# A change to a kernel

A Trainium2 kernel in raw Bass. Each change is traced through the code before it is run; then its result is given, and at the end why.

## The inputs

The reference program's inputs, by name, type and shape:

~~~text
x: float32 [16, 128, 256]
ctx_1024: float32 [16, 128, 256]
L0_attn_Wq: float32 [256, 1024]
L0_attn_Wk: float32 [256, 1024]
L0_attn_Wv: float32 [256, 1024]
L0_attn_Wg: float32 [256, 1024]
L0_attn_Wo: float32 [1024, 256]
L0_xattn_W: float32 [256, 256]
L0_ffn_gate_w: float32 [8, 256]
L0_ffn_down_w: float32 [8, 64, 256]
L0_ffn_down_b: float32 [8, 64]
L0_ffn_up_w: float32 [8, 256, 64]
L0_ffn_up_b: float32 [8, 256]
~~~

## The kernel

This version passes the check below. Parts that the changes do not touch are left out, as marked.

~~~python
from contextlib import ExitStack
import numpy as np
import concourse.bass as bass
from concourse import mybir
P = 128
F32 = mybir.dt.float32
F32R = mybir.dt.float32r
U32 = mybir.dt.uint32
ALU = mybir.AluOpType
ACT = mybir.ActivationFunctionType
AX = mybir.AxisListType.X
LN_EPS = 1e-5
NORM_EPS = 1e-12
TOPW_EPS = 1e-8
LEVELS = 7
BLOCK = 32
OUTER = LEVELS - 1
INNER = 5
KEEPS = INNER
CARRIES = OUTER - 1
def shape_constants(sequences):
    ident = np.eye(P, dtype=np.float32)
    s = np.arange(P)[:, None] % BLOCK
    t = np.arange(BLOCK)[None, :]
# ... lines 25 to 31 stand in the diff
    B, T, D = x.shape
    H = wq.shape[1] // P
    KC = D // P
    GB = 4
    NG = B // GB
    N = GB * T
    U = NG * H
    E = gateT.shape[1]
    BN = expert.shape[0] // E
    TOP_K = 2
    assert T == P and D == 256 and N == 512 and E == 8 and TOP_K * BN == P and H == 8
    with ExitStack() as stack:
        def sb(name, shape, dt=F32):
            return stack.enter_context(nc.sbuf_tensor(name, shape, dt))
        def bank(name):
            return stack.enter_context(nc.psum_tensor(name, [P, 512], F32))
        def sem(name):
            return stack.enter_context(nc.semaphore(name))
# ... lines 50 to 52 left out
        wo_sb = sb("wo_sb", [P, H, D])
        xw_sb = sb("xw_sb", [P, KC, D])
        gate_sb = sb("gate_sb", [P, KC, E])
        upb_sb = sb("upb_sb", [P, D])
        ident = sb("ident", [P, P])
        N_IN = GB * BLOCK
        owned = sb("owned", [P, INNER, N_IN])
        lanes = sb("lanes", [P, 2])
# ... lines 61 to 64 left out
        x_buf = sb("x_buf", [P, 2, GB, D])
        ctx_sb = sb("ctx_sb", [P, GB, D])
# ... lines 67 to 71 left out
        xn = sb("xn", [P, GB, D])
# ... lines 73 to 81 left out
        blocks = sb("blocks", [P, GB, BLOCK])
# ... lines 83 to 85 left out
        x_mid = sb("x_mid", [P, GB, D])
# ... lines 87 to 90 left out
        hidden = probs
# ... lines 92 to 96 left out
        gated = sb("gated", [P, KC, GB, E])
        logits = sb("logits", [P, GB, E])
        gate_max = sb("gate_max", [P, GB])
        gate_exp = sb("gate_exp", [P, GB, E])
        gate_sum = sb("gate_sum", [P, GB])
        top_val = sb("top_val", [P, GB, 8])
        top_idx = sb("top_idx", [P, GB, 8], U32)
        row_idx = sb("row_idx", [P, GB], U32)
        top_sum = sb("top_sum", [P, GB])
        top_w = sb("top_w", [P, GB, TOP_K])
        weight_k = sb("weight_k", [P, GB, TOP_K])
        weight_e = sb("weight_e", [P, GB])
        weight_col = sb("weight_col", [P, GB])
        sel = sb("sel", [P, GB, 2 * D + 1])
# ... lines 111 to 118 left out
        AT_NEAR, AT_FAR, AT_NORM = 0, 2 * BLOCK, 6 * BLOCK
        HALF = BLOCK // 2
# ... lines 121 to 128 left out
        g_mm, q_mm, k_mm, v_mm, norm_mm, level_mm, o_mm, oT_mm, wo_mm, tail_mm = (
            sem(n) for n in ("g_mm", "q_mm", "k_mm", "v_mm", "norm_mm", "level_mm", "o_mm", "oT_mm", "wo_mm",
                             "tail_mm"))
# ... lines 132 to 144 left out
        small, idx_set, weight_e_set, up_set, out_set = (
            sem(n) for n in ("small", "idx_set", "weight_e_set", "up_set", "out_set"))
        pool_mm = sem("pool_mm")
        half_mm, half_out, half_row, half_rstd = (
            (sem(n + "0"), sem(n + "1")) for n in ("half_mm", "half_out", "half_row", "half_rstd"))
        def tail_slot(n, place):
# ... lines 151 to 159 left out
            if place == "S" and h == 0 and 2 <= i < NG:
# ... lines 161 to 165 left out
            if place == "B" and h == 3 and i + 1 < NG:
# ... lines 167 to 171 left out
            if place == "B" and h == 7 and 0 <= t < NG - 2:
                found = [("downT", t, 0), ("downT", t, 1)]
            if place == "B" and h == 0 and 2 <= i < NG:
                found = [("up", i - 2, 0), ("up", i - 2, 1)]
            return found
        def fill_order():
# ... lines 178 to 191 left out
            t = NG - 1
            order.extend([("oT", U - 2), ("o", U - 1), ("downT", t - 1, 0), ("downT", t - 1, 1), ("oT", U - 1),
                          ("hid", t - 1, 0), ("up", t - 1, 0), ("up", t - 1, 1), ("gate", t, 0), ("gate", t, 1),
# ... lines 195 to 202 left out
        def freed_by(name):
            kind, n = name[0], name[1]
# ... lines 205 to 231 left out
        hidden_third = states[:, KC].rearrange("p (b t) -> p b t", b=GB)
        def up_home(b):
            if b == GB - 1:
                return ring_of(("gate", NG - 1, 1))[:, 0:D]
            return half_bank[b // 2][0][:, D * (b % 2):D * (b % 2) + D]
# ... lines 237 to 267 left out
        def _(sp):
# ... lines 269 to 276 left out
            def store(t, z):
                sp.wait_ge(out_set, 2 * t + z + 1)
                b = GB * t + 2 * z
                rows = x_mid if t < NG - 1 else last_rows
                sp.dma_start(out[b:b + 2].rearrange("b t d -> t b d"), rows[:, 2 * z:2 * z + 2]).then_inc(out_free, 16)
# ... lines 282 to 287 left out
            for dst, src in ((owned, owned_c), (lanes, lanes_c)):
                sp.dma_start(dst[:], src).then_inc(c_in, 16)
            sp.dma_start(wo_sb[:], wo.rearrange("(h p) n -> p h n", p=P)).then_inc(w_in, 16)
            load_x(1)
            for dst, src in ((xw_sb, xwT), (gate_sb, gateT)):
                sp.dma_start(dst[:], src.rearrange("(c p) n -> p c n", p=P)).then_inc(w_in, 16)
            sp.dma_start(upb_sb[:], up_b).then_inc(w_in, 16)
            load_ctxT(0)
            load_ctx(0)
            for i in range(1, NG):
                sp.wait_ge(tail_mm, TAIL["keys", i - 1, 1])
# ... lines 299 to 305 left out
                sp.wait_ge(tail_mm, TAIL["cross", i - 1, 1])
# ... lines 307 to 310 left out
            for m in range(2):
                sp.wait_ge(out_set, 2 * NG + m)
                sp.dma_start(out[B - 2 + m], last_rows[:, 2 + m]).then_inc(out_free, 16)
            sp.wait_ge(out_free, 16 * (2 * NG + 1))
        @block.gpsimd
        def _(pool):
# ... lines 317 to 335 left out
            def fetch_experts(t, sequences, k=0):
                pool.wait_ge(idx_set, t + 1 + k)
                if t < NG - 1:
                    positive(pool, out_set, 2 * t)
                for b in sequences:
                    nc.gpsimd.indirect_dma_start(
                        rows_of(t)[:, b], None, expert,
                        bass.IndirectOffsetOnAxis(ap=row_idx[:, b:b + 1], axis=0)).then_inc(sel_in[b // 2], 16)
# ... lines 344 to 365 left out
            for z, step in ((0, 1), (1, 1), (0, 2), (1, 2)):
                pool.wait_ge(half_row[z], AT_VAR if step == 1 else AT_VAR2)
# ... lines 368 to 372 left out
        def _(act):
# ... lines 374 to 432 left out
            def tail_to(dst, name, s):
                act.wait_ge(tail_mm, TAIL[name])
                nc.scalar.copy(dst, ring_of(name)[:]).then_inc(s, 1)
# ... lines 436 to 438 left out
            def probs_out(t):
                act.wait_ge(max_set, t + 1)
                src = ring_of(("scores", t, 0))
                for b in range(GB):
                    last = nc.scalar.activation(probs[:, b], src[:, T * b:T * b + T], ACT.Exp,
                                                bias=neg_max[:, b:b + 1], accum_out=prob_sum[:, b:b + 1])
                last.then_inc(probs_set, 1)
            def gate_exp_out(t, of=slice(0, GB), k=0):
                act.wait_ge(logits_set, t + 1 + k)
                nc.scalar.activation(gate_exp[:, of], logits[:, of], ACT.Exp).then_inc(gate_exp_set, 1)
            def downT_out(t, z):
                tail_to(downT[:, 2 * z:2 * z + 2].rearrange("p b c n -> p (b c n)"), ("downT", t, z), downT_set)
            def gelu(t):
                act.wait_ge(tail_mm, TAIL["hid", t, 0])
                src = ring_of(("hid", t, 0))
                for b in range(GB):
                    last = nc.scalar.activation((hidden_third if t == NG - 2 else hidden)[:, b], src[:, T * b:T * b + T], ACT.Gelu,
                                                bias=sel[:, b, 2 * D:2 * D + 1])
# ... lines 457 to 536 left out
            def half_probs(z):
                act.wait_ge(half_row[z], AT_NEG_MAX)
                for m in range(2):
                    b = 2 * z + m
                    last = nc.scalar.activation(probs[:, b], half_bank[z][0][:, T * m:T * m + T], ACT.Exp,
                                                bias=neg_max[:, b:b + 1], accum_out=prob_sum[:, b:b + 1])
# ... lines 543 to 547 left out
            def half_gelu(z):
                act.wait_ge(half_mm[z], MM_HID)
                for m in range(2):
                    b = 2 * z + m
                    nc.scalar.activation(hidden[:, b], half_bank[z][1][:, T * m:T * m + T], ACT.Gelu,
                                         bias=last_sel[:, b, 2 * D:2 * D + 1]).then_inc(half_out[z], 1)
# ... lines 554 to 565 left out
            nc.scalar.activation(gate_exp[:], logits[:], ACT.Exp, scale=1.0 / T).then_inc(gate_exp_set, 1)
# ... lines 567 to 572 left out
        def _(dve):
# ... lines 574 to 576 left out
            def ln_variance(name, src):
# ... lines 578 to 587 left out
                nc.vector.tensor_scalar(var_eps[:], mean_var[:, :, 1], LN_EPS, None, ALU.add).then_inc(ln_var, 1)
            def ln_normalize(name, src, read):
                dve.wait_ge(ln_rstd, NORM_AT[name] + 1)
                if read is not None:
                    dve.wait_ge(tail_mm, TAIL[read])
# ... lines 593 to 596 left out
            def decay(n, l):
# ... lines 598 to 602 left out
                if l < OUTER:
# ... lines 604 to 606 left out
                    nc.vector.tensor_tensor(halves(l, w, True), halves(l - 1, w, True), by, ALU.mult).then_inc(decayed, 1)
                else:
                    for operand, at, span in ((0, T - BLOCK, 2), (1, 0, 1)):
                        src, dst = (view(states, tile_q(m) + operand * N + at, [[T, GB], [1, BLOCK]])
# ... lines 611 to 622 left out
            def span_products(n):
                m = N // 2
                odd = view(alpha, 1, [[2, m]])
                nc.vector.tensor_tensor(odd, view(alpha, 0, [[2, m]]), odd, ALU.mult).then_inc(span_set, 1)
                for l in range(2, INNER + 1):
# ... lines 628 to 630 left out
                    nc.vector.tensor_tensor(spans[:, span_at(l):span_at(l) + m], view(src, at, [[2 * step, m]]),
                                            view(src, at + step, [[2 * step, m]]), ALU.mult).then_inc(span_set, 1)
            def q_decayed(n):
                dve.wait_ge(q_set, n + 1)
                dve.wait_ge(span_set, INNER * n + 1)
                nc.vector.tensor_tensor(view(states, tile_q(1), NATURAL), view(states, raw_q(n), ODD_LAST),
                                        view(alpha, 0, NATURAL), ALU.mult).then_inc(decayed, 1)
            def keep(n, k):
# ... lines 639 to 650 left out
                to = 2 ** k if k > 0 else 0
# ... lines 652 to 664 left out
            def v_scaled(n):
# ... lines 666 to 670 left out
                nc.vector.tensor_tensor(v_sb[:, pair % 2, 2 * half:2 * half + 2],
                                        ring_of(("v", n))[:].rearrange("p (b h v) -> p b h v", b=2, h=2), by,
                                        ALU.mult).then_inc(v_set, 1)
            def o_scaled(n):
# ... lines 675 to 677 left out
                nc.vector.tensor_tensor(o_sb[:], ring_of(("o", n))[:].rearrange("p (b v) -> p b v", b=GB),
                                        rnorm[:, (n - 1) % 4, 0:GB].unsqueeze(2).broadcast_to([P, GB, P]),
                                        ALU.mult).then_inc(o_set, 1)
            def residual(t):
                positive(dve, out_free, 16 * 2 * t)
                dve.wait_ge(x_in[t % 2], 16 * (t // 2 + 1))
                for z in range(2):
                    dve.wait_ge(wo_mm, 2 * t + z + 1)
                    nc.vector.tensor_tensor(x_mid[:, 2 * z:2 * z + 2], accs[z][:].rearrange("p (b d) -> p b d", b=2),
                                            x_buf[:, t % 2, 2 * z:2 * z + 2], ALU.add).then_inc(mid_set, 1)
                dve.wait_ge(mid_set, 2 * t + 2)
            def scores_max(t):
                dve.wait_ge(tail_mm, TAIL["scores", t, 0])
# ... lines 691 to 693 left out
                nc.vector.tensor_scalar(neg_max[:], row_max[:], -1.0, None, ALU.mult).then_inc(max_set, 1)
            def probs_rsum(t):
                dve.wait_ge(probs_set, t + 1)
                nc.vector.reciprocal(prob_rsum[:], prob_sum[:]).then_inc(rsum_set, 1)
            def cross_residual(t):
                dve.wait_ge(rsum_set, t + 1)
                for z in range(2):
                    dve.wait_ge(tail_mm, TAIL["cross", t, z])
                    src = ring_of(("cross", t, z))
                    for m in range(2):
                        b = 2 * z + m
                        ins = nc.vector.scalar_tensor_tensor(
                            out=x_mid[:, b], in0=src[:, D * m:D * m + D], scalar=prob_rsum[:, b:b + 1],
                            in1=x_mid[:, b], op0=ALU.mult, op1=ALU.add)
                    ins.then_inc(cross_set, 1)
# ... lines 709 to 713 left out
            def pool_rows(t):
                dve.wait_ge(x3T_set, KC * (t + 1))
                nc.vector.tensor_reduce(pooled[:], rowsT[:].rearrange("p c (b t) -> p c b t", b=GB), AX,
                                        ALU.add).then_inc(pooled_set, 1)
            def gate_products(t, of=slice(0, GB)):
                count = of.stop - of.start
                positive(dve, logits_in, t)
                nc.vector.tensor_tensor(gated[:, :, of], pooled[:, :, of].unsqueeze(3).broadcast_to([P, KC, count, E]),
                                        gate_sb[:].unsqueeze(2).broadcast_to([P, KC, count, E]),
                                        ALU.mult).then_inc(gated_set, 1)
            def gate_logits(t, of=slice(0, GB), k=0):
                count = of.stop - of.start
                dve.wait_ge(tail_mm, TAIL["gate", t, k])
                nc.vector.tensor_scalar(logits[:, of].rearrange("p b e -> p (b e)"),
                                        ring_of(("gate", t, k))[:, 0:count * E], 1.0 / T, None,
                                        ALU.mult).then_inc(logits_in, 1)
# ... lines 730 to 736 left out
            def link(ins, plain=False):
                ins.then_inc(small, 1)
                steps[0] += 1
                (wait_first if plain else dve.wait_ge)(small, steps[0])
            def choose(t, of=slice(0, GB), k=0):
# ... lines 742 to 747 left out
                for b in range(of.start, of.stop):
                    ins = nc.vector.max(top_val[:, b], gate_exp[:, b])
                link(ins, True)
                for b in range(of.start, of.stop):
                    ins = nc.vector.max_index(top_idx[:, b], top_val[:, b], gate_exp[:, b])
# ... lines 753 to 755 left out
                for j in range(TOP_K):
                    of_k = slice(BN * j, BN * j + BN)
                    ins = nc.vector.tensor_scalar(row_idx[of_k, of], top_idx[of_k, of, j], float(BN), lanes[of_k, 0:1],
                                                  ALU.mult, ALU.add)
                ins.then_inc(idx_set, 1)
            def choice_weights(t, of=slice(0, GB)):
                count = of.stop - of.start
                link(nc.vector.tensor_tensor(top_sum[:, of], top_val[:, of, 0], top_val[:, of, 1], ALU.add))
                link(nc.vector.tensor_scalar(top_sum[:, of], top_sum[:, of], TOPW_EPS, None, ALU.add))
                link(nc.vector.reciprocal(top_sum[:, of], top_sum[:, of]))
                nc.vector.tensor_scalar(weight_k[:, of], top_idx[:, of, 0:TOP_K], lanes[:, 1:2], None, ALU.is_equal)
                link(nc.vector.tensor_tensor(top_w[:, of], top_val[:, of, 0:TOP_K],
                                             top_sum[:, of].unsqueeze(2).broadcast_to([P, count, TOP_K]), ALU.mult))
                for j in range(TOP_K):
                    of_k = slice(BN * j, BN * j + BN)
                    nc.vector.tensor_copy(weight_col[of_k, of], top_w[of_k, of, j])
                link(nc.vector.tensor_tensor(weight_k[:, of], weight_k[:, of], top_w[:, of], ALU.mult))
                nc.vector.tensor_tensor(weight_e[:, of], weight_k[:, of, 0], weight_k[:, of, 1],
                                        ALU.add).then_inc(weight_e_set, 1)
            def weigh_up(t, of=slice(0, GB)):
# ... lines 776 to 778 left out
                dve.wait_ge(weight_e_set, t + 1)
                up = rows_of(t)[:, of, D:2 * D]
                nc.vector.tensor_tensor(up, up, weight_col[:, of].unsqueeze(2).broadcast_to([P, of.stop - of.start, D]),
                                        ALU.mult).then_inc(up_set, 1)
            def last_residual(t, of=(0, 1)):
                for z in of:
                    dve.wait_ge(tail_mm, TAIL["up", t, z])
                    two = slice(2 * z, 2 * z + 2)
                    nc.vector.tensor_tensor(x_mid[:, two], ring_of(("up", t, z))[:].rearrange("p (b d) -> p b d", b=2),
                                            x_mid[:, two], ALU.add).then_inc(out_set, 1)
            def tail_part(n, place):
# ... lines 790 to 794 left out
                if at == (0, "end") and i >= 2:
                    last_residual(i - 2)
# ... lines 797 to 811 left out
                if i + 1 < NG:
# ... lines 813 to 819 left out
                if t >= 0:
                    if at == (4, "late"):
                        ln_normalize(("cross", t), x_mid, ("xT", i + 1, 1) if i + 1 < NG else ("x2T", t, 1))
# ... lines 823 to 830 left out
                    if at == (6, "end"):
                        choice_weights(t)
# ... lines 833 to 883 left out
            weigh_up(NG - 2)
            o_scaled(U - 1)
            def done(ins, z):
                ins.then_inc(half_row[z], 1)
            def half_sum(z, step):
                dve.wait_ge(half_mm[z], MM_WO if step == AT_MID else MM_AV)
                two = slice(2 * z, 2 * z + 2)
                if step == AT_MID:
                    done(nc.vector.tensor_tensor(last_rows[:, two], half_bank[z][0][:].rearrange("p (b d) -> p b d", b=2),
                                                 last_rows[:, two], ALU.add), z)
                else:
                    dve.wait_ge(half_row[z], AT_RSUM)
                    for m in range(2):
                        b = 2 * z + m
                        ins = nc.vector.scalar_tensor_tensor(
                            out=last_rows[:, b], in0=half_bank[z][0][:, D * m:D * m + D], scalar=prob_rsum[:, b:b + 1],
                            in1=last_rows[:, b], op0=ALU.mult, op1=ALU.add)
                    done(ins, z)
            def half_variance(z, step):
                two = slice(2 * z, 2 * z + 2)
                dve.wait_ge(half_row[z], step)
                for b in (2 * z, 2 * z + 1):
                    ins = nc.vector.bn_stats(stats[:, b], last_rows[:, b])
                done(ins, z)
                dve.wait_ge(half_row[z], step + 1)
                for b in (2 * z, 2 * z + 1):
                    ins = nc.vector.bn_aggr(mean_var[:, b], stats[:, b])
                done(ins, z)
                dve.wait_ge(half_row[z], step + 2)
                done(nc.vector.tensor_scalar(var_eps[:, two], mean_var[:, two, 1], LN_EPS, None, ALU.add), z)
            def half_xn(z, count):
                dve.wait_ge(half_rstd[z], count)
                for b in (2 * z, 2 * z + 1):
                    ins = nc.vector.tensor_scalar(xn[:, b], last_rows[:, b], mean_var[:, b, 0:1], rstd[:, b:b + 1],
                                                  ALU.subtract, ALU.mult)
                done(ins, z)
            def half_max(z):
                two = slice(2 * z, 2 * z + 2)
# ... lines 922 to 924 left out
                dve.wait_ge(half_row[z], AT_MAX)
                done(nc.vector.tensor_scalar(neg_max[:, two], row_max[:, two], -1.0, None, ALU.mult), z)
            def half_rsum(z):
                two = slice(2 * z, 2 * z + 2)
                dve.wait_ge(half_out[z], TO_PROBS)
                done(nc.vector.reciprocal(prob_rsum[:, two], prob_sum[:, two]), z)
            def half_gated(z):
                of = pair[z]
                dve.wait_ge(pool_mm, z + 1)
                nc.vector.tensor_tensor(gated[:, :, of],
                                        view(ring_of(("gate", t, z)), 0, [[2, KC], [1, 2], [0, E]]),
                                        gate_sb[:].unsqueeze(2).broadcast_to([P, KC, 2, E]),
                                        ALU.mult).then_inc(gated_set, 1)
            def half_choose(z):
                dve.wait_ge(tail_mm, TAIL["gate", t, z])
                sums = ring_of(("gate", t, z))
                for m in range(2):
                    ins = nc.vector.max(top_val[:, 2 * z + m], sums[:, E * (m + 1):E * (m + 2)])
                link(ins, True)
                for m in range(2):
                    ins = nc.vector.max_index(top_idx[:, 2 * z + m], top_val[:, 2 * z + m],
                                              sums[:, E * (m + 1):E * (m + 2)])
                link(ins)
                dve.wait_ge(sel_in[z], 16 * 2 * t)
                for j in range(TOP_K):
                    of_k = slice(BN * j, BN * j + BN)
# ... lines 951 to 965 stand in the diff
                nc.vector.tensor_tensor(last_rows[:, two], half_bank[0][0][:].rearrange("p (b d) -> p b d", b=2),
                                        last_rows[:, two], ALU.add).then_inc(out_set, 1)
                for m in range(2):
                    dve.wait_ge(half_mm[1], MM_UP + m)
                    nc.vector.tensor_tensor(last_rows[:, 2 + m], up_home(2 + m), last_rows[:, 2 + m],
                                            ALU.add).then_inc(out_set, 1)
            t = NG - 1
            pair = (slice(0, 2), slice(2, 4))
            half_sum(0, AT_MID)
            half_variance(0, AT_MID)
            half_sum(1, AT_MID)
            half_xn(0, 1)
            half_variance(1, AT_MID)
            half_xn(1, 1)
            half_max(0)
            half_max(1)
            half_rsum(0)
            half_sum(0, AT_SUM2)
            half_variance(0, AT_SUM2)
            half_rsum(1)
            half_sum(1, AT_SUM2)
            half_xn(0, 2)
            half_variance(1, AT_SUM2)
            half_gated(0)
            last_residual(t - 1, (0,))
            half_xn(1, 2)
# ... lines 992 to 999 stand in the diff
        @block.tensor
        def _(pe):
            mm = nc.tensor.matmul
            PARTS = ((HI, HI), (HI, LO), (LO, HI))
            filled = [0]
            def fill(name):
                j = filled[0]
                assert ORDER[j] == name
                filled[0] += 1
                if j >= 4:
                    s, value = freed_by(ORDER[j - 4])
                    pe.wait_ge(s, value)
                return ring[j % 4]
            def project(w, name):
                n = name[1]
                i, h = divmod(n, H)
                dst = fill(name)
                if h == 0:
                    pe.wait_ge(xT_lo, KC * (i + 1))
                for c in range(KC):
                    for k, (a, b) in enumerate(PARTS):
                        last = mm(dst[:], w[:, a, c, P * h:P * h + P], xnT[:, i % 2, b, c],
                                  start=(c == 0 and k == 0), stop=(c == KC - 1 and k == 2))
                return last
            def project_v(n):
                i, h = divmod(n, H)
                pair, half = h // 2, h % 2
                dst = fill(("v", n))
                for k in range(2):
                    b = 2 * half + k
                    for c in range(KC):
                        for part, (a, w) in enumerate(PARTS):
                            last = mm(dst[:, 2 * P * k:2 * P * k + 2 * P], xnT[:, i % 2, a, c, T * b:T * b + T],
# ... lines 1033 to 1035 left out
            def block_products(left, right, queries, at, row, columns):
                for b in range(GB):
                    for r in range(T // BLOCK):
                        start = T * b + BLOCK * r
                        to = at + b * row
                        last = mm(lo_bank[BLOCK * r:BLOCK * r + BLOCK, to:to + columns], view(states, left + start, [[1, BLOCK]]),
                                  view(states, right + start, queries), start=True, stop=True)
                return last
            def levels(n, run):
# ... lines 1045 to 1051 left out
                for l in run:
# ... lines 1053 to 1058 left out
                    elif l == 1:
                        last = block_products(tile_k(1), raw_q(n) + 2, [[tile_q(1) - raw_q(n), 2], [4, 8], [1, 2]],
                                              HALF, ROW, BLOCK)
                    elif l < INNER:
                        last = block_products(tile_k(l), tile_q(l) + w, [[2 * w, BLOCK // (2 * w)], [1, w]],
                                              level_at(l), HALF, HALF)
                    elif l == INNER:
                        for b in range(GB):
                            m, col = b % 2, AT_NEAR + w * (b // 2)
                            for s in (0, 2 * BLOCK):
                                row = s + BLOCK * m
                                last = mm(hi_bank[row:row + BLOCK, col:col + w],
                                          view(states, tile_k(l) + T * b + s, [[1, BLOCK]]),
                                          view(states, tile_q(l) + T * b + s + w, [[1, w]]), start=True, stop=True)
                    else:
                        for b in range(GB):
                            m, col = b % 2, AT_FAR + w * (b // 2)
                            for s, of in ((0, l), (BLOCK, l - 1)):
                                row = s + 2 * BLOCK * m
                                last = mm(hi_bank[row:row + BLOCK, col:col + w],
                                          view(states, tile_k(of) + T * b + s, [[1, BLOCK]]),
                                          view(states, tile_q(l - 1) + T * b + w,
                                               [[tile_q(l) - tile_q(l - 1) + BLOCK, 2], [1, BLOCK]]),
                                          start=True, stop=True)
                    last.then_inc(level_mm, 1)
            def norms(m):
# ... lines 1085 to 1089 left out
                for a in range(2):
                    if (a == 0 and m < -1) or (a == 1 and m + 2 >= U):
                        continue
                    for b in range(GB):
                        for r in range(T // BLOCK):
                            at, to = T * b + BLOCK * r, AT_NORM + GB * a + b
                            last = mm(hi_bank[BLOCK * r:BLOCK * r + BLOCK, to:to + 1], squares[:, a, at:at + BLOCK],
                                      ones[:], start=True, stop=True)
                last.then_inc(norm_mm, 1)
            def attend(n):
                dst = fill(("o", n))
# ... lines 1101 to 1104 left out
                for b in range(GB):
                    last = mm(dst[:, P * b:P * b + P], attnT[:, b], v_sb[:, n // 2 % 2, b, n % 2], start=True, stop=True)
                last.then_inc(o_mm, 1)
            def attend_transposed(n):
                dst = fill(("oT", n))
                pe.wait_ge(o_set, n + 1)
                for b in range(GB):
                    last = nc.tensor.transpose(dst[:, P * b:P * b + P], o_sb[:, b], ident[:])
                last.then_inc(oT_mm, 1)
            def output_projection(n):
# ... lines 1115 to 1120 left out
                for b in range(GB):
                    z, m = b // 2, b % 2
                    last = mm(accs[z][:, D * m:D * m + D], oT_sb[:, n % 2, T * b:T * b + T], wo_sb[:, h],
                              start=(h == 0 and m == 0), stop=(h == H - 1 and m == 1))
                    if h == H - 1 and m == 1:
                        last.then_inc(wo_mm if i < NG - 1 else half_mm[z], 1)
            def transposed(name):
                dst = fill(name)
                c = name[2]
                for b in range(GB):
                    last = nc.tensor.transpose(dst[:, T * b:T * b + T], xn[:, b, P * c:P * c + P], ident[:])
                return last
            def scores(t):
                dst = fill(("scores", t, 0))
                pe.wait_ge(x2T_set, KC * (t + 1))
                pe.wait_ge(keys_set, KC * (t + 1))
                for b in range(GB):
                    for c in range(KC):
                        last = mm(dst[:, T * b:T * b + T], rowsT[:, c, T * b:T * b + T], projT[:, c, b],
                                  start=(c == 0), stop=(c == KC - 1))
                return last
            def probs_transposed(t):
                dst = fill(("probsT", t, 0))
                pe.wait_ge(probs_set, t + 1)
                for b in range(GB):
                    last = nc.tensor.transpose(dst[:, T * b:T * b + T], probs[:, b], ident[:])
                return last
            def cross(t, z):
                dst = fill(("cross", t, z))
                pe.wait_ge(probsT_set, t + 1)
                pe.wait_ge(ctx_in, 16 * (t + 1))
                for m in range(2):
                    b = 2 * z + m
                    last = mm(dst[:, D * m:D * m + D], probsT[:, b], ctx_sb[:, b], start=True, stop=True)
                return last
            def gate(t, of=slice(0, GB), k=0):
                dst = fill(("gate", t, k))
                pe.wait_ge(gated_set, t + 1 + k)
                count = of.stop - of.start
                for c in range(KC):
                    last = mm(dst[:, 0:count * E], ones[:].broadcast_to([P, P]),
                              gated[:, c, of].rearrange("p b e -> p (b e)"), start=(c == 0), stop=(c == KC - 1))
                return last
            def cross_keys(i, j):
                dst = fill(("keys", i, j))
                pe.wait_ge(ctxT_in, 16 * KC * (i + 1))
                for c in range(KC):
                    last = mm(dst[:], xw_sb[:, c, P * j:P * j + P], ctxT_sb[:, c].rearrange("p b t -> p (b t)"),
                              start=(c == 0), stop=(c == KC - 1))
                return last
            def down_transposed(t, z):
                dst = fill(("downT", t, z))
                pe.wait_ge(sel_in[z], 16 * 2 * (t + 1))
                for m in range(2):
                    for c in range(KC):
                        to = (KC * m + c) * P
                        last = nc.tensor.transpose(dst[:, to:to + P], rows_of(t)[:, 2 * z + m, P * c:P * c + P], ident[:])
                return last
            def hidden_units(t):
                dst = fill(("hid", t, 0))
                pe.wait_ge(downT_set, 2 * (t + 1))
                for b in range(GB):
                    for c in range(KC):
# ... lines 1184 to 1199 stand in the diff
                    if kind in ("x2T", "xT", "x3T"):
                        pe.wait_ge(ln_out, NORM_AT[{"x2T": "mid", "xT": "x", "x3T": "cross"}[kind], t] + 1)
                        last = transposed(name)
                    elif kind == "scores":
                        last = scores(t)
                    elif kind == "probsT":
                        last = probs_transposed(t)
                    elif kind == "cross":
                        last = cross(t, k)
                    elif kind == "gate":
                        last = gate(t)
                    elif kind == "keys":
                        last = cross_keys(t, k)
                    elif kind == "downT":
# ... lines 1214 to 1222 stand in the diff
            for c in range(KC):
                transposed(("xT", 0, c)).then_inc(tail_mm, 1)
            pe.wait_ge(w_split, 1)
            project(wk_sb, ("k", 0)).then_inc(k_mm, 1)
            pe.wait_ge(w_split, 2)
            project(wg_sb, ("g", 0)).then_inc(g_mm, 1)
            norms(-2)
            pe.wait_ge(w_split, 3)
            project(wq_sb, ("q", 0)).then_inc(q_mm, 1)
            project(wk_sb, ("k", 1)).then_inc(k_mm, 1)
            norms(-1)
            pe.wait_ge(w_split, 4)
            for n in range(U):
                tail_part(n, "S")
# ... lines 1237 to 1258 left out
            t = NG - 1
            output_projection(U - 2)
            attend(U - 1)
            for z in range(2):
                down_transposed(t - 1, z).then_inc(tail_mm, 1)
            attend_transposed(U - 1)
            output_projection(U - 1)
            def half_transposed(z, step):
                pe.wait_ge(half_row[z], AT_XN if step == MM_X2T else AT_XN2)
                for c in range(KC):
                    for m in range(2):
                        to = 2 * T * c + T * m
                        last = nc.tensor.transpose(half_bank[z][1][:, to:to + T], xn[:, 2 * z + m, P * c:P * c + P],
                                                   ident[:])
                last.then_inc(half_mm[z], 1)
            def half_scores(z):
                pe.wait_ge(half_out[z], TO_X2T)
                for m in range(2):
                    b = 2 * z + m
                    for c in range(KC):
                        last = mm(half_bank[z][0][:, T * m:T * m + T], lastT[:, c, T * b:T * b + T], projT[:, c, b],
# ... lines 1280 to 1286 left out
            def half_context(z):
                pe.wait_ge(half_out[z], TO_PT)
                for m in range(2):
                    b = 2 * z + m
                    last = mm(half_bank[z][0][:, D * m:D * m + D], probsT[:, b], ctx_sb[:, b], start=True, stop=True)
                last.then_inc(half_mm[z], 1)
            def half_pooled(z):
                dst = fill(("gate", t, z))
                pe.wait_ge(half_row[z], AT_XN2)
                for c in range(KC):
                    for m in range(2):
                        last = mm(dst[:, 2 * c + m:2 * c + m + 1], xn[:, 2 * z + m, P * c:P * c + P], ones[:],
                                  start=(c == 0 and m == 0), stop=(c == KC - 1 and m == 1))
                last.then_inc(pool_mm, 1)
            def half_gate(z):
                dst = ring_of(("gate", t, z))
                pe.wait_ge(gated_set, t + 1 + z)
                for c in range(KC):
                    last = mm(dst[:, E:3 * E], ones[:].broadcast_to([P, P]),
                              gated[:, c, 2 * z:2 * z + 2].rearrange("p b e -> p (b e)"),
                              start=(c == 0), stop=(c == KC - 1))
                return last
# ... lines 1309 to 1327 stand in the diff
                pe.wait_ge(s, value)
                for _ in range(count):
                    mm(ring[j % 4][:, 0:D], ident[:], xw_sb[:, 0], start=True, stop=True)
# ... lines 1331 to 1350 stand in the diff
            clock_kept(1)
# ... lines 1352 to 1367 stand in the diff
                for m in range(2):
                    b = 2 * z + m
                    for c in range(KC):
                        last = mm(half_bank[z][1][:, T * m:T * m + T], downT[:, b, c], lastT[:, c, T * b:T * b + T],
                                  start=(c == 0), stop=(c == KC - 1))
                last.then_inc(half_mm[z], 1)
            def half_up(z):
                pe.wait_ge(up_set, t + 1 + z)
                for m in range(2):
                    b = 2 * z + m
# ... lines 1378 to 1386 stand in the diff
            half_hidden(1)
            half_up(1)
def kernel(x, ctx_1024, L0_attn_Wq, L0_attn_Wk, L0_attn_Wv, L0_attn_Wg, L0_attn_Wo, L0_xattn_W,
           L0_ffn_gate_w, L0_ffn_down_w, L0_ffn_down_b, L0_ffn_up_w, L0_ffn_up_b):
    import concourse.bacc as bacc
    from concourse.bass_utils import run_bass_kernel_spmd
    E, BN, D = L0_ffn_down_w.shape
    ident, owned, lanes = shape_constants(4)
    expert = np.concatenate([L0_ffn_down_w, np.transpose(L0_ffn_up_w, (0, 2, 1)),
                             np.expand_dims(L0_ffn_down_b, 2)], axis=2)
    arrays = {
        "x": x,
        "ctx": ctx_1024,
        "ctxT": np.transpose(ctx_1024, (0, 2, 1)),
        "wq": L0_attn_Wq, "wk": L0_attn_Wk, "wv": L0_attn_Wv, "wg": L0_attn_Wg, "wo": L0_attn_Wo,
# ... lines 1402 to 1408 stand in the diff
    nc = bacc.Bacc("TRN2", target_bir_lowering=False, num_devices=1)
    args = [nc.dram_tensor(name, a.shape, mybir.dt.from_np(a.dtype), kind="ExternalInput").ap()
            for name, a in arrays.items()]
    out = nc.dram_tensor("out_dram", x.shape, F32, kind="ExternalOutput").ap()
    decoder_kernel(nc, *args, out)
    r = run_bass_kernel_spmd(nc, [arrays], core_ids=[0])
    return r.results[0]["out_dram"]
~~~

## The check

Each version is built for the chip and then run in the instruction-level simulator with its race detector on. The run must end, and the outputs must be finite and agree with the reference within bounds. A version can fail by a data race, a semaphore race, a deadlock, NaN or inf, wrong values, a read of memory that it has not written, or a refusal by the build. The simulator fills memory that was never written with NaN and refuses most reads of bytes that still belong to an earlier tile.

## Change 1, to the kernel above

~~~diff
--- before.py
+++ after.py
@@ -25,7 +25,7 @@
     owned = [(s == t) | ((t % 2 == 1) & (s == t - 1))]
     owned += [((s >> (l + 1)) == (t >> (l + 1))) & ((s >> l) % 2 == 0) & ((t >> l) % 2 == 1) for l in range(1, INNER)]
     owned = np.stack([np.tile(m, (1, sequences)) for m in owned], axis=1).astype(np.float32)
-    lanes = np.stack([np.arange(P) % (P // 2), np.arange(P)], axis=1).astype(np.float32)
+    lanes = np.stack([np.arange(P) % (P // 2), np.arange(P) % BLOCK], axis=1).astype(np.float32)
     return ident, owned, lanes
 def decoder_kernel(nc, x, ctx, ctxT, wq, wk, wv, wg, wo, xwT, gateT, expert, up_b,
                    ident_c, owned_c, lanes_c, out):
@@ -951,15 +951,26 @@
                     ins = nc.vector.tensor_scalar(row_idx[of_k, pair[z]], top_idx[of_k, pair[z], j], float(BN),
                                                   lanes[of_k, 0:1], ALU.mult, ALU.add)
                 ins.then_inc(idx_set, 1)
-            def choice_probs():
+            def last_weights():
                 nc.vector.tensor_tensor(logits[:], top_val[:], top_val[:, :, 0:1].broadcast_to([P, GB, E]),
                                         ALU.subtract).then_inc(logits_set, 1)
-                last_residual(t - 1, (1,))
+                nc.vector.tensor_scalar(weight_k[:], top_idx[:, :, 0:TOP_K], lanes[:, 1:2], None, ALU.is_equal)
                 dve.wait_ge(gate_exp_set, t + 1)
                 link(nc.vector.tensor_reduce(gate_sum[:], gate_exp[:], AX, ALU.add))
-                link(nc.vector.reciprocal(gate_sum[:], gate_sum[:]))
-                link(nc.vector.tensor_tensor(top_val[:], gate_exp[:],
-                                             gate_sum[:].unsqueeze(2).broadcast_to([P, GB, E]), ALU.mult))
+                link(nc.vector.scalar_tensor_tensor(out=top_sum[:], in0=gate_sum[:], scalar=TOPW_EPS,
+                                                    in1=gate_exp[:, :, 0], op0=ALU.mult, op1=ALU.add))
+                link(nc.vector.tensor_tensor(top_sum[:], top_sum[:], gate_exp[:, :, 1], ALU.add))
+                link(nc.vector.reciprocal(top_sum[:], top_sum[:]))
+                link(nc.vector.tensor_tensor(top_w[:], gate_exp[:, :, 0:TOP_K],
+                                             top_sum[:].unsqueeze(2).broadcast_to([P, GB, TOP_K]), ALU.mult))
+                link(nc.vector.tensor_tensor(weight_k[:], weight_k[:], top_w[:], ALU.mult))
+                nc.vector.tensor_tensor(weight_e[:], weight_k[:, :, 0], weight_k[:, :, 1],
+                                        ALU.add).then_inc(weight_e_set, 1)
+                for j in range(TOP_K):
+                    of_k = slice(BN * j, BN * j + BN)
+                    ins = nc.vector.tensor_copy(weight_col[of_k], top_w[of_k, :, j])
+                link(ins)
+                last_residual(t - 1, (1,))
             def half_last():
                 dve.wait_ge(half_mm[0], MM_UP + 1)
                 two = slice(0, 2)
@@ -992,8 +1003,7 @@
             half_choose(0)
             half_gated(1)
             half_choose(1)
-            choice_probs()
-            choice_weights(t)
+            last_weights()
             weigh_up(t, pair[0])
             weigh_up(t, pair[1])
             half_last()
@@ -1184,16 +1194,21 @@
                         last = mm(dst[:, T * b:T * b + T], downT[:, b, c], rowsT[:, c, T * b:T * b + T],
                                   start=(c == 0), stop=(c == KC - 1))
                 return last
-            def up_projection(t, z):
-                dst = fill(("up", t, z))
+            def bias(b, to):
+                z, m = b // 2, b % 2
+                rows = slice(BLOCK * z, BLOCK * z + BLOCK)
+                mm(to, weight_e[rows, b:b + 1].broadcast_to([BLOCK, P]), upb_sb[rows], start=(m == 0), stop=False)
+            def up_projections(t):
+                homes = [fill(("up", t, z)) for z in range(2)]
+                to = [homes[b // 2][:, D * (b % 2):D * (b % 2) + D] for b in range(GB)]
                 pe.wait_ge(gelu_set, t + 1)
                 pe.wait_ge(up_set, t + 1)
-                for m in range(2):
-                    b = 2 * z + m
-                    to = dst[:, D * m:D * m + D]
-                    mm(to, weight_e[:, b:b + 1].broadcast_to([P, P]), upb_sb[:], start=True, stop=False)
-                    last = mm(to, (hidden_third if t == NG - 2 else hidden)[:, b], sel[:, b, D:2 * D], start=False, stop=True)
-                return last
+                for b in (0, 2, 1, 3):
+                    bias(b, to[b])
+                for b in range(GB):
+                    last = mm(to[b], hidden[:, b], sel[:, b, D:2 * D], start=False, stop=(b % 2 == 1))
+                    if b % 2 == 1:
+                        last.then_inc(tail_mm, 1)
             def tail_part(n, place):
                 for name in tail_slot(n, place):
                     kind, t, k = name
@@ -1214,9 +1229,10 @@
                         last = down_transposed(t, k)
                     elif kind == "hid":
                         last = hidden_units(t)
-                    else:
-                        last = up_projection(t, k)
-                    last.then_inc(tail_mm, 1)
+                    elif k == 0:
+                        up_projections(t)
+                    if kind != "up":
+                        last.then_inc(tail_mm, 1)
             pe.wait_ge(ident_in, 16)
             pe.wait_ge(consts_set, 1)
             pe.wait_ge(ln_out, 1)
@@ -1309,19 +1325,20 @@
             pe.wait_ge(ctx_in, 16 * NG)
             pe.wait_ge(keys_set, KC * NG)
             third_home = {}
-            def third_up(b, product):
-                z, m = b // 2, b % 2
-                if m == 0 and product == 0:
-                    third_home[z] = fill(("up", t - 1, z))
+            def third_bias(m):
+                if m == 0:
+                    for z in range(2):
+                        third_home[z] = fill(("up", t - 1, z))
                     pe.wait_ge(gelu_set, t)
                     pe.wait_ge(up_set, t)
-                to = third_home[z][:, D * m:D * m + D]
-                if product == 0:
-                    mm(to, weight_e[:, b:b + 1].broadcast_to([P, P]), upb_sb[:], start=True, stop=False)
-                else:
-                    last = mm(to, hidden_third[:, b], sel[:, b, D:2 * D], start=False, stop=True)
-                    if m == 1:
-                        last.then_inc(tail_mm, 1)
+                for z in range(2):
+                    bias(2 * z + m, third_home[z][:, D * m:D * m + D])
+            def third_up(b):
+                z, m = b // 2, b % 2
+                last = mm(third_home[z][:, D * m:D * m + D], hidden_third[:, b], sel[:, b, D:2 * D],
+                          start=False, stop=(m == 1))
+                if m == 1:
+                    last.then_inc(tail_mm, 1)
             def clock_kept(count):
                 j = filled[0]
                 s, value = freed_by(ORDER[j - 4])
@@ -1331,20 +1348,19 @@
             hidden_units(t - 1).then_inc(tail_mm, 1)
             clock_kept(2)
             half_transposed(0, MM_X2T)
-            third_up(0, 0)
+            third_bias(0)
             half_scores(0)
             half_transposed(1, MM_X2T)
-            third_up(0, 1)
+            third_bias(1)
             half_scores(1)
             half_probsT(0)
-            third_up(1, 0)
+            third_up(0)
             half_context(0)
             half_probsT(1)
-            third_up(1, 1)
+            third_up(1)
             half_context(1)
-            for b in (2, 3):
-                for product in range(2):
-                    third_up(b, product)
+            third_up(2)
+            third_up(3)
             half_pooled(0)
             half_transposed(0, MM_X3T)
             half_gate(0).then_inc(tail_mm, 1)
@@ -1352,16 +1368,16 @@
             half_pooled(1)
             half_transposed(1, MM_X3T)
             half_gate(1).then_inc(tail_mm, 1)
-            clock_kept(8)
-            def half_bias(z):
+            clock_kept(4)
+            def half_bias():
                 pe.wait_ge(weight_e_set, t + 1)
-                pe.wait_ge(half_row[z], AT_SUM2)
-                for m in range(2):
-                    b = 2 * z + m
-                    if b == GB - 1:
-                        pe.wait_ge(idx_set, t + 2)
-                    mm(up_home(b), weight_e[:, b:b + 1].broadcast_to([P, P]), upb_sb[:],
-                       start=(m == 0 or b == GB - 1), stop=False)
+                pe.wait_ge(half_row[0], AT_SUM2)
+                pe.wait_ge(half_row[1], AT_SUM2)
+                pe.wait_ge(idx_set, t + 2)
+                for b in (0, 2, 1):
+                    bias(b, up_home(b))
+                rows = slice(BLOCK, 2 * BLOCK)
+                mm(up_home(3), weight_e[rows, 3:4].broadcast_to([BLOCK, P]), upb_sb[rows], start=True, stop=False)
             def half_hidden(z):
                 pe.wait_ge(downT_set, 2 * t + 1 + z)
                 pe.wait_ge(half_out[z], TO_X3T)
@@ -1378,9 +1394,8 @@
                     pe.wait_ge(half_out[z], TO_GELU + m)
                     mm(up_home(b), hidden[:, b], last_sel[:, b, D:2 * D],
                        start=False, stop=(m == 1 or z == 1)).then_inc(half_mm[z], 1)
-            half_bias(0)
+            half_bias()
             down_transposed(t, 0).then_inc(tail_mm, 1)
-            half_bias(1)
             half_hidden(0)
             down_transposed(t, 1).then_inc(tail_mm, 1)
             half_up(0)
@@ -1402,7 +1417,7 @@
         "xwT": np.transpose(L0_xattn_W),
         "gateT": np.transpose(L0_ffn_gate_w),
         "expert": np.reshape(expert, (E * BN, 2 * D + 1)),
-        "up_b": np.pad(L0_ffn_up_b, ((0, P - E), (0, 0))),
+        "up_b": np.tile(np.pad(L0_ffn_up_b, ((0, BLOCK - E), (0, 0))), (P // BLOCK, 1)),
         "ident_c": ident, "owned_c": owned, "lanes_c": lanes,
     }
     arrays = {name + "_dram": np.ascontiguousarray(a) for name, a in arrays.items()}
~~~

### Trace

1. The hunks in order.
- `lanes[:, 1]` becomes `p % 32` instead of `p`.
- `choice_probs` and `choice_weights(t)` are replaced, for the last group, by `last_weights`. It touches `logits`, `weight_k`, `gate_sum`, `top_sum`, `top_w`, `weight_e`, `weight_col`, `small`, `weight_e_set`, `out_set`.
- A new `bias(b, to)` is a matmul with K=32 on partitions `32z:32z+32`. `up_projections` fills two ring banks at once.
- PE `tail_part` calls it at `k == 0` and skips the common increment for "up".
- `third_bias` and `third_up` fill both ("up", NG-2, z) banks early.
- `clock_kept(8)` becomes `clock_kept(4)`. `half_bias()` merges both halves.
- `up_b` is padded to 32 rows and tiled four times, still [128, D].

2. Values of the bias. `weight_k[p] = (top_idx == p % 32) * top_w`. Rows 0..7 of each 32-block hold the expert weights and rows 8..31 hold 0. `upb_sb` has the same layout. `top_idx` and `top_w` are equal on all partitions, because the gate sums come from `ones.broadcast_to([P, P])`. Rows 0:32 (z=0) and 32:64 (z=1) therefore give the full sum. Both operands start on the same partition, 0 or 32, which the Trainium skill ("TensorE: Matmul & The Clock Gate") lists as legal row tile positions. The `[BLOCK, P]` broadcast gives 128 output partitions.

3. Written-bits in `up_projections`. Order 0, 2, 1, 3: b=0 starts bank `homes[0]` on columns 0:256 and b=2 starts `homes[1]`. Then b=1 and b=3 write columns 256:512 with `start=False`. The Trainium skill ("PSUM — Partial Sum Buffer") states that a start clears the bits of the whole bank on the written quadrants. So b=1 and b=3 overwrite and set their bits. The four up matmuls then add onto set bits. No second start hits either bank in between, so the sums are right. `third_bias(0)` and `third_bias(1)` follow the same pattern. The `half_scores` and `half_transposed` between them write `half_bank`, not `third_home`.

4. Row tiles in one bank. Does a bank get writes from two different row tiles at once? The same page warns that it must not. Bias matmuls of tile row 0 go to `homes[0]` and those of tile row 32 go to `homes[1]`, so the two K=32 tiles stay in separate banks. In `up_projections` the last bias is b=3 (bank 1) and the next matmul is up b=0 (bank 0, full array). In `half_bias`, b=0 and b=1 use `half_bank[0][0]` from row 0. b=2 uses `half_bank[1][0]` and b=3 uses the gate ring bank, both from row 32. A K=32 write followed later by a K=128 write into one bank remains. The measured collision is for row tiles of one tiling mode, and matmuls end in program order. The Trainium skill does not say more on mixed modes, so a residual risk stands here.

5. `tail_mm` counts. Before: one increment per ("up", t, z). After: increments at b=1 and b=3, in the order z=0, z=1, and none from `tail_part`. For `k == 1` no branch runs. `TAIL` values are unchanged. `third_up(1)` and `third_up(3)` increment as before. `hidden` replaces `hidden_third` safely: the "up" slot runs for t = i-2 ≤ NG-3, and `gelu` writes `hidden` for those t.

6. Early fills: can they deadlock? `fill` at j waits on `freed_by(ORDER[j-4])`. In `up_projections`, ("up", t, 1) is now filled before the z=0 matmuls. Its predecessor four places back cannot be ("up", t, 0). Its consumer could only block if placed after `last_residual` on DVE; the order list and `freed_by` are left out. At the end the order is downT0, downT1, oT(U-1), hid, up0, up1. So up0 waits on downT0's copy and up1 waits on downT1's copy. `hidden_units(t-1)` has already waited `downT_set >= 2*(t)`, which covers both. The early fill in `third_bias(0)` passes at once.

7. `last_weights`, reads on DVE.
- `logits` reads `top_val`, ordered by `link(ins, True)` in `half_choose`.
- `weight_k` reads `top_idx`, ordered by the `link(ins)` after `max_index`.
- The write of `weight_k` has no increment of its own. It is read after five links on later instructions, the same shape as in `choice_weights`.
- ACT writes `gate_exp = exp(logits / T)` in sorted order, so entries 0 and 1 are the top two. `dve.wait_ge(gate_exp_set, t + 1)` orders the read.

Old weight: (e_j/S) / ((e_0+e_1)/S + eps). New weight: e_j / (S·eps + e_0 + e_1). These are equal. All `scalar_tensor_tensor` inputs start at partition 0.

8. Overwrite of `weight_e`. Its earlier readers are now `third_bias(0/1)` on PE. DVE waited on `tail_mm` for ("gate", t, 1) in `half_choose(1)`, which PE increments after those matmuls. The write is ordered.

9. `weight_col` and `weigh_up`. The copies now follow the `weight_e_set` increment. `link(ins)` on the last copy makes DVE wait on `small` before `weigh_up` reads `weight_col`. The old `weight_col` reader, `weigh_up(NG - 2)`, lies many links back.

10. The move of `last_residual(t - 1, (1,))`. It reads the ring bank of ("up", t-1, 1) and now comes after `weight_e_set`. Was that increment guarding the bank? Ring slots: up0 at j, up1 at j+1, gate0 at j+2, gate1 at j+3, then most likely downT(t,0) at j+4 and downT(t,1) at j+5; the rest of the list is left out. `fill` for j+5 waits on `freed_by(up1)`, presumably `out_set`. DVE reaches that increment without needing anything past `third_up(3)`, so no cycle forms. `clock_kept(4)` writes the j+4 slot after `freed_by(up0)`, met by `last_residual(t - 1, (0,))`. `half_bias` writes `half_bank` and the gate1 bank, not up1. The order of `out_set` increments is unchanged, so the SP store waits hold.

11. Does the expert fetch depend on that residual? For t = NG-1, `fetch_experts` skips the `out_set` wait and writes `rows_of(t)`, read as `last_sel`. It waits on `idx_set`, which came before the residual in the old code too. `last_sel` could alias other memory; its definition is left out. The residual touches only `x_mid` and the up1 bank.

12. `half_bias` waits. It needs `weight_e_set >= t+1`, `half_row[z] >= AT_SUM2` and `idx_set >= t+2`. All are raised on DVE before or within `last_weights`, which up to its `weight_e_set` increment needs only ACT's exp. `half_bank[z][0]` was last read by `half_sum(z, AT_SUM2)`, and `weight_e_set` comes later on DVE. The gate1 bank was last read by `half_choose(1)`, covered by `idx_set`. Bits: b=0 starts, b=1 overwrites, b=2 starts (m=0), b=3 starts. `half_up` adds. `half_bias(1)` moved ahead of `down_transposed(t, 0)`, whose slot is j+4, a different bank from gate1.

13. Weighing. Values, written-bits and semaphore counts close. The riskiest new access is the K=32 row-tiled bias write into a bank that a full-array matmul accumulates into next; the order `(0, 2, 1, 3)` keeps the two row tiles in separate banks. The next risk is the moved `last_residual`, closed by the `freed_by` wait in `fill`. A bank-conflict report or a deadlock in the unprinted mid-loop order is possible but not shown by the printed lines. The forecast is a pass.

Verdict before the run: it passes the check (chance of passing: 77 in 100).

### Result

The version passed the check. It also gave the right result on a Trainium2 chip.

## Why change 1 passed

A near version failed with a data race:

~~~text
PsumBankConflict: PSUM bank conflict (core 0): PE WRITE(ring1) and the earlier PE WRITE(ring1) both use PSUM bank 5, partitions 0-31, and nothing orders them: the earlier instruction is PE instruction #2977 and engine PE is only synchronized with PE instructions through #2914. PSUM collision: two Tensor Engine matmuls from different row tiles (stationary operands at SBUF partitions 0 and 32, tiling mode 32x128) write the same PSUM bank quadrant (partitions 0-127 and 0-127) without ordering. The PE array runs different row tiles of one tiling mode concurrently; on trn2 this is NRT error 1004 (PSUM_COLLISION) at 4 or more fp32 columns per matmul and silently wrong sums at 1-2 columns.
[cut]
~~~

From that version to this one (the hunks that bear on the fault; 7 others are left out):

~~~diff
--- before.py
+++ after.py
@@ -1185,17 +1195,19 @@
                                   start=(c == 0), stop=(c == KC - 1))
                 return last
-            def bias(to, b, start):
-                rows = slice(BLOCK * b, BLOCK * b + BLOCK)
-                mm(to, weight_e[rows, b:b + 1].broadcast_to([BLOCK, P]), upb_sb[rows], start=start, stop=False)
-            def up_projection(t, z):
-                dst = fill(("up", t, z))
+            def bias(b, to):
+                z, m = b // 2, b % 2
+                rows = slice(BLOCK * z, BLOCK * z + BLOCK)
+                mm(to, weight_e[rows, b:b + 1].broadcast_to([BLOCK, P]), upb_sb[rows], start=(m == 0), stop=False)
+            def up_projections(t):
+                homes = [fill(("up", t, z)) for z in range(2)]
+                to = [homes[b // 2][:, D * (b % 2):D * (b % 2) + D] for b in range(GB)]
                 pe.wait_ge(gelu_set, t + 1)
                 pe.wait_ge(up_set, t + 1)
-                for m in range(2):
-                    b = 2 * z + m
-                    to = dst[:, D * m:D * m + D]
-                    bias(to, b, True)
-                    last = mm(to, (hidden_third if t == NG - 2 else hidden)[:, b], sel[:, b, D:2 * D], start=False, stop=True)
-                return last
+                for b in (0, 2, 1, 3):
+                    bias(b, to[b])
+                for b in range(GB):
+                    last = mm(to[b], hidden[:, b], sel[:, b, D:2 * D], start=False, stop=(b % 2 == 1))
+                    if b % 2 == 1:
+                        last.then_inc(tail_mm, 1)
             def tail_part(n, place):
                 for name in tail_slot(n, place):
~~~

The change could most easily have broken at the new K=32 bias matmuls. The deciding rule comes from the Trainium skill ("PSUM — Partial Sum Buffer"): two TensorE writes from different row tiles of one tiling mode must not reach the same bank and quadrant unordered. The near version's message states the same rule.

The near version chose `rows = slice(BLOCK * b, BLOCK * b + BLOCK)`. In `up_projection(t, 0)`, sequences 0 and 1 share one ring bank (columns 0:256 and 256:512), with operands at partitions 0 and 32. That matches the message: two writes to `ring1`, "stationary operands at SBUF partitions 0 and 32, tiling mode 32x128". The pair is likely the bias matmuls of b=0 and b=1; the message does not name the source lines. The full-array matmul between them carries no wait.

This version uses `rows = slice(BLOCK * z, BLOCK * z + BLOCK)`. Both bias writes into `homes[0]` come from row tile 0 and both into `homes[1]` from row tile 32, so in one call each bank gets its K=32 writes from one row tile. `start=(m == 0)` clears the bits once per bank, so the second bias overwrites and the up products add. The original kernel was safe because its bias used `broadcast_to([P, P])` over all 128 rows.

The trace in hindsight. Step 4 decided it: row tile 0 writes `homes[0]` and row tile 32 writes `homes[1]`. Step 13 is false in "the order `(0, 2, 1, 3)` keeps the two row tiles in separate banks": the separation comes from `BLOCK * z` in `rows` and holds in any order of b. Step 10 is false in "without needing anything past `third_up(3)`": before that residual DVE runs `half_choose(1)`, which waits on `TAIL["gate", t, 1]`, and PE raises that count in `half_gate(1)`, after `third_up(3)`. Its conclusion stands, because `half_gate(1)` still comes before the fills in `down_transposed(t, 0)` and `down_transposed(t, 1)`.

Steps 6, 10, 11 and 12 rested on left-out lines or guesses: `ORDER`, `freed_by`, the slots j+4 and j+5, and `last_sel`. The pass settles the deadlock doubt and shows the checker accepts a K=32 write followed by a full-array write into one bank. The chip run gave the right result with that pattern.

To carry over. When a matmul is narrowed to a 32-partition row tile, list for each PSUM bank the start partitions of all such matmuls that write it. Two different start partitions of one tiling mode in one bank and quadrant with no wait or explicit drain between them collide, even on disjoint columns.
